# A change to a kernel

A Trainium2 kernel in Tile. Each change is traced through the code before it is run; then its result is given, and at the end why.

## The inputs

From the reference program:

~~~python
kernel_name = 'mk_gnn_ffn_d2_gnn_r32_b5c84f'
~~~

The reference program's inputs, by name, type and shape:

~~~text
x: float32 [10000, 512]
src: int32 [5000]
dst: int32 [5000]
edge_type_2: int32 [5000]
edge_weight1: float32 [5000, 1]
L0_gnn_basis1: float32 [30, 512, 512]
L0_gnn_att1: float32 [2, 30]
L0_gnn_gate_w1: float32 [2, 512, 1]
L0_gnn_root1: float32 [512, 512]
L0_gnn_bias1: float32 [512]
L0_gnn_basis2: float32 [30, 512, 512]
L0_gnn_att2: float32 [2, 30]
L0_gnn_gate_w2: float32 [2, 512, 1]
L0_gnn_root2: float32 [512, 512]
L0_gnn_bias2: float32 [512]
L0_ffn_gate_w: float32 [512, 16]
L0_ffn_w1: float32 [16, 512, 64]
L0_ffn_b1: float32 [16, 64]
L0_ffn_w2: float32 [16, 64, 512]
L0_ffn_b2: float32 [16, 512]
L0_ffn_sw1: float32 [512, 64]
L0_ffn_sb1: float32 [64]
L0_ffn_sw2: float32 [64, 512]
L0_ffn_sb2: float32 [512]
L1_gnn_eps: float32 [4]
L1_gnn_We: float32 [4, 1, 512]
L1_gnn_be: float32 [4, 512]
L1_gnn_W1: float32 [4, 512, 512]
L1_gnn_b1: float32 [4, 512]
L1_gnn_gamma: float32 [4, 512]
L1_gnn_beta: float32 [4, 512]
L1_gnn_W2: float32 [4, 512, 512]
L1_gnn_b2: float32 [4, 512]
L1_ffn_w_up: float32 [64, 512]
L1_ffn_w_down: float32 [512, 64]
~~~

## The kernel

This version passes the check below. Parts that the changes do not touch are left out, as marked.

~~~python
from contextlib import ExitStack
import concourse.bass as bass
import concourse.tile as tile
from concourse import mybir
from concourse._compat import with_exitstack
from concourse.masks import make_identity
F32 = mybir.dt.float32
BF = mybir.dt.bfloat16
I32 = mybir.dt.int32
AF = mybir.ActivationFunctionType
OP = mybir.AluOpType
AX = mybir.AxisListType
PSUM = bass.MemoryType.PSUM
P = 128
N = 10000
D = 512
KC = D // P
E = 5000
ET = 40
# ... lines 20 to 25 stand in the diff
RELATIONS = 2
BASES = 30
EXPERTS = 16
H = 64
CAP = 625
CT = (CAP + P - 1) // P
LAYERS = 4
LN_EPS = 1e-5
BN_EPS = 1e-5
Q_EPS = 1e-5
ROUND = float(3 << 22)
def block_tiles(b):
    return [(a, min(P, N - (b * 4 + a) * P)) for a in range(4) if (b * 4 + a) * P < N]
def block_parts(b):
    tiles = block_tiles(b)
    full = sum(n == P for _, n in tiles)
    return [(P, 0, full)] + [(n, a, a + 1) for a, n in tiles if n < P]
def block_cols(b):
    return min(512, N - b * 512)
@with_exitstack
def gnn_ffn_kernel(ctx: ExitStack, tc: tile.TileContext, I, out, dram):
    nc = tc.nc
    consts = ctx.enter_context(tc.tile_pool(name="consts", bufs=1))
    xn_d = dram("xn_d", [N, D])
    r1_d = dram("r1_d", [N + SPARE, D])
    x1_d = dram("x1_d", [N + SPARE, D])
# ... lines 52 to 58 stand in the diff
    make_identity(nc, ident)
    row_i = consts.tile([P, P], I32, name="row_i")
    nc.gpsimd.iota(row_i, pattern=[[1, P]], base=0, channel_multiplier=0)
    col_i = consts.tile([P, 1], I32, name="col_i")
    nc.gpsimd.iota(col_i, pattern=[[0, 1]], base=0, channel_multiplier=1)
    irow = consts.tile([P, P], F32, name="irow")
    nc.vector.tensor_copy(irow, row_i)
    irow_b = consts.tile([P, P], BF, name="irow_b")
    nc.vector.tensor_copy(irow_b, row_i)
    ip = consts.tile([P, 1], F32, name="ip")
# ... lines 69 to 76 stand in the diff
    nc.vector.memset(ones, 1.0)
    last_p = consts.tile([P, 1], F32, name="last_p")
    nc.vector.tensor_scalar(last_p, ip, float(P - 1), None, op0=OP.is_equal)
    last_sel = consts.tile([P, P], F32, name="last_sel")
    nc.vector.tensor_scalar(last_sel, ones, last_p, None, op0=OP.mult)
    eps_t = consts.tile([P, 1], F32, name="eps_t")
    nc.vector.memset(eps_t, LN_EPS)
    def clear_spare(pool, d):
        a = SPARE // P
        zero = pool.tile([P, D], F32, name="zero")
        nc.gpsimd.memset(zero, 0.0)
        nc.sync.dma_start(
            d[N:, :].rearrange("(p a) d -> p a d", a=a),
            zero[:, None, :].to_broadcast([P, a, D]),
        )
    def rows_to(sb, d, b, store=False):
        for n, a0, a1 in block_parts(b):
            r0 = (b * 4 + a0) * P
            v = d[r0 : r0 + n * (a1 - a0), :].rearrange("(a p) d -> p a d", p=n)
            s = sb[:n, a0:a1, :]
            nc.sync.dma_start(v, s) if store else nc.sync.dma_start(s, v)
    def row_broadcast(pool, d, width, name):
        t = pool.tile([P, width], F32, name=name)
        nc.sync.dma_start(t, bass.AP(tensor=d.tensor, offset=d.offset, ap=[[0, P], [1, width]]))
        return t
    def load_square(pool, d, name):
        t = pool.tile([P, KC, D], F32, name=name)
        nc.sync.dma_start(t, d.rearrange("(k p) o -> p k o", p=P))
        return t
    evac = [0]
    def copy_out(dst, src):
        evac[0] += 1
        if evac[0] % 2:
            nc.scalar.copy(dst, src)
        else:
            nc.vector.tensor_copy(dst, src)
    def layernorm(small, dst, src, tiles, parts):
        st = small.tile([P, 4, 6], F32, name="ln_st")
        mv = small.tile([P, 4, 2], F32, name="ln_mv")
        rs = small.tile([P, 4], F32, name="ln_rs")
        for a, n in tiles:
            nc.vector.bn_stats(st[:n, a, :], src[:n, a, :])
            nc.vector.bn_aggr(mv[:n, a, :], st[:n, a, :])
        for n, a0, a1 in parts:
            nc.scalar.activation(rs[:n, a0:a1], mv[:n, a0:a1, 1], AF.Sqrt, bias=eps_t[:n], scale=1.0)
            nc.vector.reciprocal(rs[:n, a0:a1], rs[:n, a0:a1])
        for a, n in tiles:
            nc.vector.tensor_scalar(
                dst[:n, a, :], src[:n, a, :], mv[:n, a, 0:1], rs[:n, a : a + 1],
                op0=OP.subtract, op1=OP.mult,
            )
    def transposed(tp, pt, src, tiles, cols, name="xT"):
        xT = tp.tile([P, KC, 512], F32, name=name)
        for k in range(KC):
            ps = pt.tile([P, 512], F32, name="ps_t")
            for a, n in tiles:
                nc.tensor.transpose(
                    ps[:, a * P : a * P + n], src[:n, a, k * P : (k + 1) * P], ident[:n, :n]
                )
            copy_out(xT[:, k, :cols], ps[:, :cols])
        return xT
    def sort_edges(tag, key_d, partner_d, attr_d, table, wk, ps, keep):
# ... lines 139 to 152 left out
        own = wk.tile([P, ET], F32, name="own")
# ... lines 154 to 167 left out
        hits = wk.tile([P, ET, P], BF, name="hits")
# ... lines 169 to 180 left out
        stores = []
# ... lines 182 to 189 left out
        srt = keep.tile([P, ET, 4], F32, name=f"srt_{tag}")
        nc.sync.dma_start(srt, table.rearrange("(t p) c -> p t c", p=P))
        key = keep.tile([P, ET], F32, name=f"key_{tag}")
        nc.vector.tensor_copy(key, srt[:, :, 0])
        gidx = keep.tile([P, ET], I32, name=f"gidx_{tag}")
        nc.vector.tensor_copy(gidx, srt[:, :, 1])
        start = keep.tile([P, ET], F32, name=f"start_{tag}")
        ps_l = ps.tile([P, ET], F32, name="ps_s")
# ... lines 198 to 206 left out
        tno = irow[:, :ET]
        later = keep.tile([P, ET], F32, name=f"later_{tag}")
        nc.vector.tensor_tensor(later, start, tno, OP.is_lt)
        before = wk.tile([P, ET], F32, name="before")
        eq = wk.tile([P, P], F32, name="eq")
        for t in range(ET):
            ps_k = ps.tile([P, P], F32, name="ps_s")
            nc.tensor.transpose(ps_k, key[:, t : t + 1].to_broadcast([P, P]), ident)
            nc.vector.scalar_tensor_tensor(
                eq, ps_k, key[:, t : t + 1], below, op0=OP.is_equal, op1=OP.mult,
                accum_out=before[:, t : t + 1],
            )
        first = wk.tile([P, ET], F32, name="first")
        w = wk.tile([P, ET], F32, name="w_se")
        nc.vector.tensor_scalar(first, before, 0.0, None, op0=OP.is_equal)
        nc.vector.tensor_tensor(w, start, tno, OP.is_ge)
        nc.vector.tensor_mul(first, first, w)
        nc.vector.tensor_scalar(w, key, float(N), None, op0=OP.is_lt)
        nc.vector.tensor_mul(first, first, w)
        spare = wk.tile([P, ET], F32, name="spare")
        nc.vector.tensor_scalar(spare, tno, float(P), ip, op0=OP.mult, op1=OP.add)
        nc.vector.tensor_scalar(spare, spare, float(N), None, op0=OP.add)
        nc.vector.tensor_sub(w, key, spare)
        nc.vector.tensor_mul(w, w, first)
        nc.vector.tensor_add(w, w, spare)
        sidx = keep.tile([P, ET], I32, name=f"sidx_{tag}")
        nc.vector.tensor_copy(sidx, w)
        both = wk.tile([ET, 2], F32, name="both")
        for i, v in enumerate((key, start)):
            ps_f = ps.tile([P, ET], F32, name="ps_s")
            nc.tensor.matmul(ps_f[:ET, :1], lhsT=v, rhs=last_p, start=True, stop=True)
            nc.vector.tensor_copy(both[:, i : i + 1], ps_f[:ET, :1])
        f = wk.tile([ET, 4], F32, name="f_se")
        nc.vector.tensor_tensor(f[:, 0:1], both[:, 1:2], ip[:ET], OP.is_equal)
        nc.vector.tensor_scalar(f[:, 1:2], both[:, 0:1], float(N), None, op0=OP.is_lt)
        nc.vector.tensor_mul(f[:, 0:1], f[:, 0:1], f[:, 1:2])
        nc.vector.tensor_scalar(f[:, 2:3], ip[:ET], float(N + EDGE_SLOTS), None, op0=OP.add)
        nc.vector.tensor_sub(f[:, 3:4], both[:, 0:1], f[:, 2:3])
        nc.vector.tensor_mul(f[:, 3:4], f[:, 3:4], f[:, 0:1])
# ... lines 246 to 252 stand in the diff
        )
    def scatter_add(dst, idx, src):
        return nc.gpsimd.indirect_dma_start(
            out=dst, out_offset=bass.IndirectOffsetOnAxis(ap=idx, axis=0), in_=src, in_offset=None,
            compute_op=OP.add,
        )
    def relation_weights(basis, att_d, pool, stream, tag):
        att = row_broadcast(pool, att_d, RELATIONS * BASES, f"att_{tag}")
        ws = [pool.tile([P, KC, D], F32, name=f"w_{tag}_{r}") for r in range(RELATIONS)]
        for b in range(BASES):
            t = stream.tile([P, KC, D], F32, name="basis")
            nc.sync.dma_start(t, basis[b].rearrange("(k p) o -> p k o", p=P))
            for r in range(RELATIONS):
                c = att[:, r * BASES + b : r * BASES + b + 1]
                if b == 0:
                    nc.vector.tensor_scalar(ws[r], t, c, None, op0=OP.mult)
                else:
                    nc.vector.scalar_tensor_tensor(ws[r], t, c, ws[r], op0=OP.mult, op1=OP.add)
        return ws
    def rgcn_edges(tag, meta, src_d, relu, ws, gate_d, dst_d):
        with ExitStack() as s:
            fix = s.enter_context(tc.tile_pool(name=f"re_fix_{tag}", bufs=1))
            wk = s.enter_context(tc.tile_pool(name=f"re_wk_{tag}", bufs=3))
            pk = s.enter_context(tc.tile_pool(name=f"re_pk_{tag}", bufs=1, space=PSUM))
            pa = s.enter_context(tc.tile_pool(name=f"re_pa_{tag}", bufs=3, space=PSUM))
            po = s.enter_context(tc.tile_pool(name=f"re_po_{tag}", bufs=2, space=PSUM))
            gate = row_broadcast(fix, gate_d, RELATIONS * D, "gate")
            of_rel = fix.tile([P, ET, RELATIONS], F32, name="of_rel")
            nc.vector.tensor_scalar(of_rel[:, :, 0], meta["attr"], 0.0, None, op0=OP.is_equal)
            nc.vector.tensor_scalar(of_rel[:, :, 1], meta["attr"], 0.0, None, op0=OP.not_equal)
            ps_f = pk.tile([RELATIONS * ET, D], F32, name="ps_f")
            stores = []
            def through_weights(aT, m):
                ps_o = po.tile([P, D], F32, name="ps_o")
# ... lines 287 to 314 left out
                ps_k = pk.tile([P, P], F32, name="ps_k")
                nc.tensor.transpose(ps_k, kt.to_broadcast([P, P]), ident)
                same = wk.tile([P, RELATIONS, P], F32, name="same")
                over = wk.tile([P, RELATIONS, ET], F32, name="over")
# ... lines 319 to 331 left out
                    ps_a = pa.tile([P, 2, RELATIONS * P], F32, name="ps_a")
# ... lines 333 to 349 left out
                ps_a = pa.tile([P, 2, RELATIONS * P], F32, name="ps_a")
# ... lines 351 to 359 left out
    def rgcn_nodes(src_d, root, bias, dst_d, pools, norm_d=None, plus_d=None):
        ld, tp, small, pt, po = pools
        for b in range(NB):
            tiles, parts, cols = block_tiles(b), block_parts(b), block_cols(b)
            x = ld.tile([P, 4, D], F32, name="x_in")
# ... lines 365 to 382 left out
                ps_o = po.tile([P, D], F32, name="ps_o")
# ... lines 384 to 392 left out
    meta_pool = ctx.enter_context(tc.tile_pool(name="meta", bufs=1))
    with ExitStack() as s:
        wpool = s.enter_context(tc.tile_pool(name="w_rel1", bufs=1))
        with ExitStack() as n:
            ld = n.enter_context(tc.tile_pool(name="ld1", bufs=2))
            tp = n.enter_context(tc.tile_pool(name="tp1", bufs=2))
            fix = n.enter_context(tc.tile_pool(name="fix1", bufs=1))
            small = n.enter_context(tc.tile_pool(name="small1", bufs=3))
            wk = n.enter_context(tc.tile_pool(name="sort1", bufs=1))
            stream = n.enter_context(tc.tile_pool(name="stream1", bufs=2))
            pt = n.enter_context(tc.tile_pool(name="pt1", bufs=3, space=PSUM))
            po = n.enter_context(tc.tile_pool(name="po1", bufs=3, space=PSUM))
            ps = n.enter_context(tc.tile_pool(name="ps1", bufs=2, space=PSUM))
            clear_spare(fix, r1_d)
            root = load_square(fix, I["L0_gnn_root1"], "root")
            bias = row_broadcast(fix, I["L0_gnn_bias1"], D, "bias")
            rgcn_nodes(I["x"], root, bias, r1_d, (ld, tp, small, pt, po), norm_d=xn_d)
            by_src = sort_edges("s", I["src"], I["dst"], I["edge_type_2"], by_src_d, wk, ps, meta_pool)
            ws = relation_weights(I["L0_gnn_basis1"], I["L0_gnn_att1"], wpool, stream, "1")
        rgcn_edges("1", by_src, xn_d, False, ws, I["L0_gnn_gate_w1"], r1_d)
    with ExitStack() as s:
        wpool = s.enter_context(tc.tile_pool(name="w_rel2", bufs=1))
        with ExitStack() as n:
            ld = n.enter_context(tc.tile_pool(name="ld2", bufs=2))
            tp = n.enter_context(tc.tile_pool(name="tp2", bufs=2))
            fix = n.enter_context(tc.tile_pool(name="fix2", bufs=1))
            small = n.enter_context(tc.tile_pool(name="small2", bufs=3))
            wk = n.enter_context(tc.tile_pool(name="sort2", bufs=1))
            stream = n.enter_context(tc.tile_pool(name="stream2", bufs=2))
            pt = n.enter_context(tc.tile_pool(name="pt2", bufs=3, space=PSUM))
            po = n.enter_context(tc.tile_pool(name="po2", bufs=3, space=PSUM))
            ps = n.enter_context(tc.tile_pool(name="ps2", bufs=2, space=PSUM))
            clear_spare(fix, x1_d)
            root = load_square(fix, I["L0_gnn_root2"], "root")
            bias = row_broadcast(fix, I["L0_gnn_bias2"], D, "bias")
# ... lines 428 to 433 stand in the diff
        prob = fx.tile([P, NT, EXPERTS], F32, name="prob")
        nc.vector.memset(prob, -1.0)
        tok = fx.tile([P, EXPERTS, CT], I32, name="tok")
        score = fx.tile([P, EXPERTS, CT], F32, name="score")
        w1 = fx.tile([P, EXPERTS, KC, H], F32, name="w1")
        w2 = fx.tile([H + 1, EXPERTS, D], F32, name="w2")
        b1 = fx.tile([H, EXPERTS], F32, name="b1")
        hs = []
        for i in range(2):
            h = fx.tile([H + 1, 5 * P], F32, name=f"hs{i}")
            nc.vector.memset(h[H : H + 1, :], 1.0)
            hs.append(h)
        with ExitStack() as n:
            fix = n.enter_context(tc.tile_pool(name="ffn_fix", bufs=1))
            ld = n.enter_context(tc.tile_pool(name="ffn_ld", bufs=2))
            tp = n.enter_context(tc.tile_pool(name="ffn_tp", bufs=2))
            small = n.enter_context(tc.tile_pool(name="ffn_small", bufs=3))
            pt = n.enter_context(tc.tile_pool(name="ffn_pt", bufs=3, space=PSUM))
            pl = n.enter_context(tc.tile_pool(name="ffn_pl", bufs=2, space=PSUM))
            ph = n.enter_context(tc.tile_pool(name="ffn_ph", bufs=1, space=PSUM))
            po = n.enter_context(tc.tile_pool(name="ffn_po", bufs=2, space=PSUM))
# ... lines 455 to 463 left out
            for b in range(NB):
                tiles, parts, cols = block_tiles(b), block_parts(b), block_cols(b)
                x = ld.tile([P, 4, D], F32, name="x_in")
# ... lines 467 to 492 left out
                ps_h = ph.tile([H, 512], F32, name="ps_h")
# ... lines 494 to 500 left out
                    ps_o = po.tile([P, D], F32, name="ps_o")
# ... lines 502 to 506 left out
        with nc.allow_non_contiguous_dma(reason="small, once"):
# ... lines 508 to 511 left out
        with ExitStack() as n:
            wk = n.enter_context(tc.tile_pool(name="top_wk", bufs=1))
            oh = n.enter_context(tc.tile_pool(name="top_oh", bufs=3))
            pc = n.enter_context(tc.tile_pool(name="top_pc", bufs=2, space=PSUM))
            pr = n.enter_context(tc.tile_pool(name="top_pr", bufs=1, space=PSUM))
# ... lines 517 to 524 left out
                ps = pc.tile([P, EXPERTS], F32, name="ps_c")
# ... lines 526 to 545 left out
            tot = wk.tile(full, F32, name="tot")
# ... lines 547 to 553 left out
                    ps = pc.tile([P, 512], F32, name="ps_c")
# ... lines 555 to 566 left out
                    ps = pc.tile([P, 512], F32, name="ps_c")
# ... lines 568 to 577 left out
            part_i = wk.tile(full, I32, name="part_i")
            lo = wk.tile(full, BF, name="lo")
            hi = wk.tile(full, BF, name="hi")
# ... lines 581 to 594 left out
            ps_t = pr.tile([P, EXPERTS, 5, CT], F32, name="ps_t")
            for t in range(NT):
                at = oh.tile([P, EXPERTS, P], BF, name="at")
# ... lines 598 to 601 left out
                of = oh.tile([P, EXPERTS, CT], BF, name="of")
# ... lines 603 to 625 left out
        with ExitStack() as n:
            tp = n.enter_context(tc.tile_pool(name="ex_tp", bufs=2))
            wk = n.enter_context(tc.tile_pool(name="ex_wk", bufs=6))
            pt = n.enter_context(tc.tile_pool(name="ex_pt", bufs=3, space=PSUM))
            ph = n.enter_context(tc.tile_pool(name="ex_ph", bufs=2, space=PSUM))
            po = n.enter_context(tc.tile_pool(name="ex_po", bufs=3, space=PSUM))
            for e in range(EXPERTS):
                chunks = [(c, min(P, CAP - c * P)) for c in range(CT)]
                xT = tp.tile([P, KC, CT * P], F32, name="xT")
                for c, n_ in chunks:
                    x = wk.tile([P, D], F32, name="x_tok")
                    gather(x[:n_], xf_d, tok[:n_, e, c : c + 1])
                    ps = pt.tile([P, KC, P], F32, name="ps_t")
# ... lines 639 to 644 left out
                for c0, c1 in ((0, 512), (512, CAP)):
                    ps_h = ph.tile([H, 512], F32, name="ps_h")
                    for k in range(KC):
                        nc.tensor.matmul(
                            ps_h[:, : c1 - c0], lhsT=w1[:, e, k, :], rhs=xT[:, k, c0:c1],
                            start=k == 0, stop=k == KC - 1,
                        )
                    nc.scalar.activation(
                        h[:H, c0:c1], ps_h[:, : c1 - c0], AF.Gelu_apprx_tanh, bias=b1[:, e : e + 1], scale=1.0
                    )
                stores = []
                for c, n_ in chunks:
                    ps_y = po.tile([P, D], F32, name="ps_y")
                    nc.tensor.matmul(
                        ps_y[:n_], lhsT=h[:, c * P : c * P + n_], rhs=w2[:, e, :], start=True, stop=True
                    )
                    y = wk.tile([P, D], F32, name="y")
                    nc.vector.tensor_scalar(y[:n_], ps_y[:n_], score[:n_, e, c : c + 1], None, op0=OP.mult)
                    st = scatter_add(x2_d, tok[:n_, e, c : c + 1], y[:n_])
                    for o in stores:
                        tc.declare_no_dep(st.ins, o.ins, reason="an expert takes a token once")
                    stores.append(st)
    gx = ctx.enter_context(tc.tile_pool(name="gine_fix", bufs=1))
    one_eps = row_broadcast(gx, I["L1_gnn_eps"], LAYERS, "one_eps")
# ... lines 669 to 684 stand in the diff
            s_ = wk.tile([P, 4], F32, name=f"s_{name}")
            mag = wk.tile([P, flat_w.shape[1]], F32, name=f"mag_{name}")
            nc.vector.memset(s_[:, 0:1], 0.0)
            nc.vector.tensor_reduce(s_[:rows, 0:1], flat_w, AX.X, OP.add, apply_absolute_value=True)
            ps_s = ps.tile([P, 1], F32, name="ps_s")
            nc.tensor.matmul(ps_s, lhsT=ones, rhs=s_[:, 0:1], start=True, stop=True)
            nc.vector.tensor_scalar(s_[:, 1:2], ps_s, 1.0 / (H * D), Q_EPS, op0=OP.mult, op1=OP.max)
            nc.vector.reciprocal(s_[:, 2:3], s_[:, 1:2])
            nc.vector.tensor_scalar(mag[:rows], flat_w, s_[:rows, 2:3], ROUND, op0=OP.mult, op1=OP.add)
            nc.vector.tensor_scalar(mag[:rows], mag[:rows], ROUND, 1.0, op0=OP.subtract, op1=OP.min)
            nc.vector.tensor_scalar(flat_w, mag[:rows], -1.0, s_[:rows, 1:2], op0=OP.max, op1=OP.mult)
        up = wk.tile([H, D], F32, name="up")
        nc.sync.dma_start(up, I["L1_ffn_w_up"])
        ternary(up, H, "up")
        down = wk.tile([P, KC, H], F32, name="down")
        nc.sync.dma_start(down, I["L1_ffn_w_down"].rearrange("(k p) h -> p k h", p=P))
        ternary(down, P, "down")
        for k in range(KC):
            ps_u = ps.tile([P, P], F32, name="ps_u")
            nc.tensor.transpose(ps_u[:, :H], up[:, k * P : (k + 1) * P], ident[:H, :H])
            nc.vector.tensor_copy(upT[:, k, :], ps_u[:, :H])
# ... lines 706 to 767 stand in the diff
        sc = small.tile([P, 6], F32, name="f_sc")
        nc.vector.bn_stats(st[:n], x[:n])
        nc.vector.bn_aggr(mv[:n], st[:n])
        nc.scalar.activation(sc[:n, 0:1], mv[:n, 1:2], AF.Sqrt, bias=eps_t[:n], scale=1.0)
        nc.vector.reciprocal(sc[:n, 0:1], sc[:n, 0:1])
        q = wk.tile([P, D], F32, name="q")
        nc.vector.tensor_scalar(
            q[:n], x[:n], mv[:n, 0:1], sc[:n, 0:1], op0=OP.subtract, op1=OP.mult
        )
        def quantize(v, s_):
            nc.vector.tensor_reduce(s_[:, 0:1], v, AX.X, OP.max, apply_absolute_value=True)
            nc.vector.tensor_scalar(s_[:, 0:1], s_[:, 0:1], Q_EPS, None, op0=OP.max)
            nc.vector.reciprocal(s_[:, 0:1], s_[:, 0:1])
            nc.vector.tensor_scalar(s_[:, 0:1], s_[:, 0:1], 127.0, None, op0=OP.mult)
            nc.vector.reciprocal(s_[:, 1:2], s_[:, 0:1])
            nc.vector.tensor_scalar(v, v, s_[:, 0:1], ROUND, op0=OP.mult, op1=OP.add)
            nc.vector.tensor_scalar(v, v, ROUND, 127.0, op0=OP.subtract, op1=OP.min)
            nc.vector.tensor_scalar(v, v, -128.0, s_[:, 1:2], op0=OP.max, op1=OP.mult)
        quantize(q[:n], sc[:n, 1:3])
        ps_q = pt.tile([P, KC, P], F32, name="ps_q")
        for k in range(KC):
            nc.tensor.transpose(ps_q[:, k, :n], q[:n, k * P : (k + 1) * P], ident[:n, :n])
        qT = wk.tile([P, KC, P], F32, name="qT")
        nc.scalar.copy(qT[:, :, :n], ps_q[:, :, :n])
        ps_h = pm.tile([P, P], F32, name="ps_m")
        for k in range(KC):
            nc.tensor.matmul(
                ps_h[:n, :H], lhsT=qT[:, k, :n], rhs=upT[:, k, :], start=k == 0, stop=k == KC - 1
            )
        h = small.tile([P, H], F32, name="h")
        nc.vector.tensor_scalar(h[:n], ps_h[:n, :H], 0.0, ROUND, op0=OP.max, op1=OP.add)
        nc.vector.tensor_scalar(h[:n], h[:n], ROUND, 127.0, op0=OP.subtract, op1=OP.min)
        quantize(h[:n], sc[:n, 3:5])
        ps_g = pm.tile([P, P], F32, name="ps_m")
        nc.tensor.transpose(ps_g[:H, :n], h[:n], ident[:n, :n])
        hT = small.tile([H, P], F32, name="hT")
        nc.scalar.copy(hT[:, :n], ps_g[:H, :n])
# ... lines 805 to 843 stand in the diff
            nc.vector.reciprocal(sm[:, :, 2], sm[:, :, 2])
# ... lines 845 to 889 stand in the diff
    import concourse.bacc as bacc
    from concourse.bass_utils import run_bass_kernel_spmd
    nc = bacc.Bacc("TRN2", target_bir_lowering=False, num_devices=1)
    arrays, args = {}, {}
    for name, a in inputs.items():
        a = np.ascontiguousarray(a)
        arrays[f"in_{name}"] = a
        args[name] = nc.dram_tensor(f"in_{name}", a.shape, mybir.dt.from_np(a.dtype), kind="ExternalInput").ap()
    out = nc.dram_tensor("out_0", _OUT[0], mybir.dt.from_np(np.dtype(_OUT[1])), kind="ExternalOutput").ap()
    def dram(name, shape):
        return nc.dram_tensor(name, shape, F32, kind="Internal").ap()
    with tile.TileContext(nc) as tc:
        gnn_ffn_kernel(tc, args, out, dram)
    r = run_bass_kernel_spmd(nc, [arrays], core_ids=[0])
    return r.results[0]["out_0"]
~~~

## The check

Each version is built for the chip and then run in the instruction-level simulator with its race detector on. The run must end, and the outputs must be finite and agree with the reference within bounds. A version can fail by a data race, a semaphore race, a deadlock, NaN or inf, wrong values, a read of memory that it has not written, or a refusal by the build. The simulator fills memory that was never written with NaN and refuses most reads of bytes that still belong to an earlier tile. Tile gives a tile its slot at its first write; tiles of one tag take their slots in the order in which the code first writes them, while other ready work may be reordered; a deadlock over slots is found when the kernel is built.

## Change 1, to the kernel above

~~~diff
--- before.py
+++ after.py
@@ -20,6 +20,7 @@
 EP = E // ET
 SENT = 16000.0
 EDGE_SLOTS = ET * P
+EB = EDGE_SLOTS // 512
 SPARE = EDGE_SLOTS + P
 NT = (N + P - 1) // P
 NB = (N + 511) // 512
@@ -52,7 +53,8 @@
     xf_d = dram("xf_d", [N, D])
     x2_d = dram("x2_d", [N, D])
     xg_d = dram("xg_d", [N, D])
-    z_d = dram("z_d", [N + SPARE, D])
+    el_d = dram("el_d", [2 * NT * P, 1])
+    pos_d = dram("pos_d", [NT * P, 1])
     by_src_d = dram("by_src_d", [EDGE_SLOTS, 4])
     by_dst_d = dram("by_dst_d", [EDGE_SLOTS, 4])
     ident = consts.tile([P, P], F32, name="ident")
@@ -69,8 +71,10 @@
     nc.vector.tensor_copy(ip, col_i)
     below = consts.tile([P, P], F32, name="below")
     nc.vector.tensor_scalar(below, irow, ip, None, op0=OP.is_lt)
+    above = consts.tile([P, P], F32, name="above")
+    nc.vector.tensor_scalar(above, irow, ip, None, op0=OP.is_gt)
     above_b = consts.tile([P, P], BF, name="above_b")
-    nc.vector.tensor_scalar(above_b, irow, ip, None, op0=OP.is_gt)
+    nc.vector.tensor_copy(above_b, above)
     ones_b = consts.tile([P, P], BF, name="ones_b")
     nc.vector.memset(ones_b, 1.0)
     ones = consts.tile([P, P], F32, name="ones")
@@ -246,7 +250,145 @@
         nc.vector.tensor_add(f[:, 3:4], f[:, 3:4], f[:, 2:3])
         fidx = keep.tile([ET, 1], I32, name=f"fidx_{tag}")
         nc.vector.tensor_copy(fidx, f[:, 3:4])
-        return dict(key=key, gidx=gidx, sidx=sidx, start=start, later=later, fidx=fidx, attr=srt[:, :, 2])
+        return dict(
+            key=key, gidx=gidx, sidx=sidx, start=start, later=later, fidx=fidx, attr=srt[:, :, 2]
+        )
+    def place_nodes(meta, wk, ps, keep):
+        key = meta["key"]
+        tno = irow[:, :ET]
+        after = wk.tile([P, ET], F32, name="before")
+        eq = wk.tile([P, P], F32, name="eq")
+        for t in range(ET):
+            ps_k = ps.tile([P, P], F32, name="ps_s")
+            nc.tensor.transpose(ps_k, key[:, t : t + 1].to_broadcast([P, P]), ident)
+            nc.vector.scalar_tensor_tensor(
+                eq, ps_k, key[:, t : t + 1], above, op0=OP.is_equal, op1=OP.mult,
+                accum_out=after[:, t : t + 1],
+            )
+        rep = wk.tile([P, ET], F32, name="rep")
+        w = wk.tile([P, ET], F32, name="w_se")
+        nc.vector.tensor_scalar(rep, after, 0.0, None, op0=OP.is_equal)
+        nc.vector.tensor_tensor(w, meta["start"], tno, OP.is_ge)
+        nc.vector.tensor_mul(rep, rep, w)
+        nc.vector.tensor_scalar(w, key, float(N), None, op0=OP.is_lt)
+        nc.vector.tensor_mul(rep, rep, w)
+        kr = keep.tile([P, ET], F32, name="keyrep")
+        nc.vector.tensor_scalar(kr, key, 1.0, None, op0=OP.add)
+        nc.vector.tensor_mul(kr, kr, rep)
+        nc.vector.tensor_scalar(kr, kr, 1.0, None, op0=OP.subtract)
+        ki = wk.tile([P, ET], I32, name="ki")
+        part_i = wk.tile([P, ET], I32, name="kpart")
+        lo = wk.tile([P, ET], BF, name="klo")
+        hi = wk.tile([P, ET], BF, name="khi")
+        nc.vector.tensor_copy(ki, key)
+        nc.vector.tensor_scalar(part_i, ki, P - 1, None, op0=OP.bitwise_and)
+        nc.vector.tensor_copy(lo, part_i)
+        nc.vector.tensor_scalar(part_i, ki, 7, None, op0=OP.logical_shift_right)
+        nc.vector.tensor_copy(hi, part_i)
+        oh_lo = wk.tile([P, ET, P], BF, name="hits")
+        nc.vector.tensor_tensor(
+            oh_lo, irow_b[:, None, :].to_broadcast([P, ET, P]), lo[:, :, None].to_broadcast([P, ET, P]),
+            OP.is_equal,
+        )
+        oh_hi = wk.tile([P, ET, NT], BF, name="oh_hi")
+        nc.vector.tensor_tensor(
+            oh_hi, irow_b[:, None, :NT].to_broadcast([P, ET, NT]),
+            hi[:, :, None].to_broadcast([P, ET, NT]), OP.is_equal,
+        )
+        ps_c = ps.tile([P, P], F32, name="ps_s")
+        for t in range(ET):
+            nc.tensor.matmul(
+                ps_c[:NT], lhsT=oh_hi[:, t, :], rhs=oh_lo[:, t, :], start=t == 0, stop=t == ET - 1
+            )
+        nid = wk.tile([P, P], F32, name="nid")
+        nc.vector.tensor_scalar(nid, ip.to_broadcast([P, P]), float(P), None, op0=OP.mult)
+        nc.vector.tensor_add(nid, nid, irow)
+        free = wk.tile([P, P], F32, name="free")
+        incl = wk.tile([P, P], F32, name="incl")
+        rk = wk.tile([P, P], F32, name="rk")
+        nc.vector.tensor_scalar(free[:NT], ps_c[:NT], 0.0, None, op0=OP.is_equal)
+        nc.vector.tensor_scalar(rk[:NT], nid[:NT], float(N), None, op0=OP.is_lt)
+        nc.vector.tensor_mul(free[:NT], free[:NT], rk[:NT])
+        nc.vector.tensor_tensor_scan(incl[:NT], ones[:NT], free[:NT], 0.0, OP.mult, OP.add)
+        tot = wk.tile([P, 1], BF, name="tot_f")
+        nc.vector.tensor_copy(tot[:NT], incl[:NT, P - 1 : P])
+        ps_o = ps.tile([P, P], F32, name="ps_s")
+        nc.tensor.matmul(ps_o[:NT, :1], lhsT=above_b[:NT, :NT], rhs=tot[:NT], start=True, stop=True)
+        off = wk.tile([P, 1], F32, name="off_f")
+        nc.vector.tensor_copy(off[:NT], ps_o[:NT, :1])
+        nc.vector.tensor_sub(rk[:NT], incl[:NT], free[:NT])
+        nc.vector.tensor_scalar(rk[:NT], rk[:NT], off[:NT], None, op0=OP.add)
+        base = wk.tile([P, P], F32, name="pos_base")
+        nc.vector.tensor_scalar(base[:NT], rk[:NT], float(EDGE_SLOTS), None, op0=OP.add)
+        nc.sync.dma_start(pos_d.rearrange("(h l) o -> h (l o)", l=P), base[:NT])
+        nc.vector.tensor_scalar(nid[:NT], nid[:NT], float(NT * P), None, op0=OP.add)
+        nc.vector.tensor_sub(rk[:NT], rk[:NT], nid[:NT])
+        nc.vector.tensor_mul(rk[:NT], rk[:NT], free[:NT])
+        nc.vector.tensor_add(rk[:NT], rk[:NT], nid[:NT])
+        ps_t = ps.tile([P, P], F32, name="ps_s")
+        nc.tensor.transpose(ps_t[:, :NT], rk[:NT], ident[:NT, :NT])
+        el_i = wk.tile([P, NT], I32, name="el_i")
+        nc.vector.tensor_copy(el_i, ps_t[:, :NT])
+        node = wk.tile([P, NT], F32, name="node_no")
+        nc.vector.tensor_scalar(node, irow[:, :NT], float(P), ip, op0=OP.mult, op1=OP.add)
+        def scatter_words(d, idx, src, n):
+            stores = []
+            for t in range(n):
+                st = nc.gpsimd.indirect_dma_start(
+                    out=d, out_offset=bass.IndirectOffsetOnAxis(ap=idx[:, t : t + 1], axis=0),
+                    in_=src[:, t : t + 1], in_offset=None,
+                )
+                for o in stores:
+                    tc.declare_no_dep(st.ins, o.ins, reason="each has a row of its own")
+                stores.append(st)
+        none = wk.tile([P, 2 * NT], F32, name="none")
+        nc.gpsimd.memset(none, 0.0)
+        nc.sync.dma_start(el_d.rearrange("(p a) o -> p (a o)", p=P), none)
+        scatter_words(el_d, el_i, node, NT)
+        nr = wk.tile([P, ET], F32, name="nr")
+        nr_b = wk.tile([P, ET], BF, name="nr_b")
+        nc.vector.tensor_scalar(nr, rep, -1.0, 1.0, op0=OP.mult, op1=OP.add)
+        nc.vector.tensor_copy(nr_b, nr)
+        ps_n = ps.tile([P, P], F32, name="ps_s")
+        nc.tensor.matmul(ps_n[:, :ET], lhsT=ones_b, rhs=nr_b, start=True, stop=True)
+        per = wk.tile([P, ET], F32, name="per")
+        nc.vector.tensor_copy(per, ps_n[:, :ET])
+        cum = wk.tile([P, ET], F32, name="cum")
+        nc.vector.tensor_tensor_scan(cum, ones[:, :ET], per, 0.0, OP.mult, OP.add)
+        nc.vector.tensor_sub(cum, cum, per)
+        ps_m = ps.tile([P, P], F32, name="ps_s")
+        nc.tensor.matmul(ps_m[:, :ET], lhsT=above_b, rhs=nr_b, start=True, stop=True)
+        nc.vector.tensor_add(cum, cum, ps_m[:, :ET])
+        nc.vector.tensor_scalar(cum, cum, float(N - EDGE_SLOTS), None, op0=OP.add)
+        nc.vector.tensor_mul(cum, cum, nr)
+        fill_i = wk.tile([P, ET], I32, name="fill_i")
+        nc.vector.tensor_copy(fill_i, cum)
+        fill = wk.tile([P, NT], F32, name="fill")
+        for t in range(ET):
+            gather(fill[:, t : t + 1], el_d, fill_i[:, t : t + 1])
+        at = fill[:, :ET]
+        nc.vector.tensor_sub(w, key, at)
+        nc.vector.tensor_mul(w, w, rep)
+        nc.vector.tensor_add(at, at, w)
+        full = (N - EDGE_SLOTS) // P
+        rest = N - EDGE_SLOTS - full * P
+        with nc.allow_non_contiguous_dma(reason="small, once"):
+            nc.sync.dma_start(
+                fill[:, ET : ET + full], el_d[: full * P, :].rearrange("(t p) o -> p (t o)", p=P)
+            )
+            nc.sync.dma_start(fill[:rest, ET + full : NT], el_d[full * P : full * P + rest, :])
+        node_at = keep.tile([P, NT], I32, name="node_at")
+        nc.vector.tensor_copy(node_at[:, : NT - 1], fill[:, : NT - 1])
+        nc.vector.tensor_copy(node_at[:rest, NT - 1 :], fill[:rest, NT - 1 :])
+        slot = wk.tile([P, ET], F32, name="slot")
+        nc.vector.tensor_scalar(slot, tno, float(P), ip, op0=OP.mult, op1=OP.add)
+        scatter_words(pos_d, node_at, slot, ET)
+        gp = wk.tile([P, ET], F32, name="gp")
+        for t in range(ET):
+            gather(gp[:, t : t + 1], pos_d, meta["gidx"][:, t : t + 1])
+        gpos = keep.tile([P, ET], I32, name="gpos")
+        nc.vector.tensor_copy(gpos, gp)
+        return dict(meta, kr=kr, node_at=node_at, gpos=gpos)
     def gather(dst, src, idx):
         nc.gpsimd.indirect_dma_start(
             out=dst, out_offset=None, in_=src, in_offset=bass.IndirectOffsetOnAxis(ap=idx, axis=0)
@@ -428,6 +570,7 @@
             rgcn_nodes(r1_d, root, bias, x1_d, (ld, tp, small, pt, po), plus_d=I["x"])
             ws = relation_weights(I["L0_gnn_basis2"], I["L0_gnn_att2"], wpool, stream, "2")
             by_dst = sort_edges("d", I["dst"], I["src"], I["edge_weight1"].rearrange("e o -> (e o)"), by_dst_d, wk, ps, meta_pool)
+            by_dst = place_nodes(by_dst, wk, ps, meta_pool)
         rgcn_edges("2", by_src, r1_d, True, ws, I["L0_gnn_gate_w2"], x1_d)
     with ExitStack() as s:
         fx = s.enter_context(tc.tile_pool(name="moe_fix", bufs=1))
@@ -669,16 +812,15 @@
     nc.vector.tensor_scalar(one_eps, one_eps, 1.0, None, op0=OP.add)
     bn_eps = gx.tile([P, 1], F32, name="bn_eps")
     nc.vector.memset(bn_eps, BN_EPS)
-    cols4 = gx.tile([P, 3, LAYERS, KC], F32, name="cols4")
-    b1c, gac, bec = (cols4[:, i] for i in range(3))
+    cols4 = gx.tile([P, 4, LAYERS, KC], F32, name="cols4")
+    b1c, gac, bec, b2c = (cols4[:, i] for i in range(4))
     with nc.allow_non_contiguous_dma(reason="small, once"):
-        for t, n in ((b1c, "L1_gnn_b1"), (gac, "L1_gnn_gamma"), (bec, "L1_gnn_beta")):
+        for t, n in ((b1c, "L1_gnn_b1"), (gac, "L1_gnn_gamma"), (bec, "L1_gnn_beta"), (b2c, "L1_gnn_b2")):
             nc.sync.dma_start(t, I[n].rearrange("l (k p) -> p l k", p=P))
     upT = gx.tile([P, KC, H], F32, name="upT")
     downT = gx.tile([H, D], F32, name="downT")
     with ExitStack() as n:
         wk = n.enter_context(tc.tile_pool(name="q_wk", bufs=1))
-        clear_spare(wk, z_d)
         ps = n.enter_context(tc.tile_pool(name="q_ps", bufs=1, space=PSUM))
         def ternary(w, rows, name):
             flat_w = w if len(w.shape) == 2 else w.rearrange("p k h -> p (k h)")
@@ -706,62 +848,86 @@
             ps_d = ps.tile([P, P], F32, name="ps_d")
             nc.tensor.transpose(ps_d[:H, :], down[:, k, :], ident)
             nc.vector.tensor_copy(downT[:, k * P : (k + 1) * P], ps_d[:H, :])
-    with ExitStack() as n:
-        ld = n.enter_context(tc.tile_pool(name="g0_ld", bufs=3))
-        small = n.enter_context(tc.tile_pool(name="g0_small", bufs=3))
-        for b in range(NB):
-            tiles, parts = block_tiles(b), block_parts(b)
-            x = ld.tile([P, 4, D], F32, name="x_in")
-            rows_to(x, x2_d, b)
-            layernorm(small, x, x, tiles, parts)
-            rows_to(x, xg_d, b, store=True)
-            z = ld.tile([P, 4, D], F32, name="z0")
-            for n_, a0, a1 in parts:
-                nc.scalar.mul(z[:n_, a0:a1], x[:n_, a0:a1], one_eps[:n_, 0:1])
-            rows_to(z, z_d, b, store=True)
+    node_at = by_dst["node_at"]
     wl = ctx.enter_context(tc.tile_pool(name="gine_w", bufs=1))
-    def gine_edges(l):
-        with ExitStack() as s:
-            fix = s.enter_context(tc.tile_pool(name=f"ge_fix_{l}", bufs=1))
-            wk = s.enter_context(tc.tile_pool(name=f"ge_wk_{l}", bufs=4))
-            pk = s.enter_context(tc.tile_pool(name=f"ge_pk_{l}", bufs=2, space=PSUM))
-            pf = s.enter_context(tc.tile_pool(name=f"ge_pf_{l}", bufs=1, space=PSUM))
-            po = s.enter_context(tc.tile_pool(name=f"ge_po_{l}", bufs=3, space=PSUM))
-            we = row_broadcast(fix, I["L1_gnn_We"][l, 0], D, "we")
-            be = row_broadcast(fix, I["L1_gnn_be"][l], D, "be")
-            ps_f = pf.tile([ET, D], F32, name="ps_f")
-            stores = []
-            for t in range(ET):
-                kt = by_dst["key"][:, t : t + 1]
-                x = wk.tile([P, D], F32, name="x", bufs=6)
-                gather(x, xg_d, by_dst["gidx"][:, t : t + 1])
-                m = wk.tile([P, D], F32, name="m")
-                nc.vector.scalar_tensor_tensor(
-                    m, we, by_dst["attr"][:, t : t + 1], be, op0=OP.mult, op1=OP.add
-                )
-                nc.vector.tensor_add(m, m, x)
-                nc.scalar.activation(m, m, AF.Relu)
-                ps_k = pk.tile([P, P], F32, name="ps_k")
-                nc.tensor.transpose(ps_k, kt.to_broadcast([P, P]), ident)
-                same = wk.tile([P, P], F32, name="same")
-                nc.vector.tensor_scalar(same, ps_k, kt, None, op0=OP.is_equal)
-                over = wk.tile([P, ET], F32, name="over")
+    big = wl.tile([P, KC, N], F32, name="feat")
+    def block(k, b):
+        return big[:, k, b * 512 : b * 512 + block_cols(b)]
+    def gine_edge_tile(l, t, wk, px, ps_f, we, be):
+        kt = by_dst["key"][:, t : t + 1]
+        x = wk.tile([P, D], F32, name="x", bufs=4)
+        gather(x, xg_d, by_dst["gpos"][:, t : t + 1])
+        m = wk.tile([P, D], F32, name="m", bufs=2)
+        nc.vector.scalar_tensor_tensor(m, we, by_dst["attr"][:, t : t + 1], be, op0=OP.mult, op1=OP.add)
+        nc.vector.tensor_add(m, m, x)
+        nc.scalar.activation(m, m, AF.Relu)
+        ps_k = px.tile([P, P], F32, name="ps_x")
+        nc.tensor.transpose(ps_k, by_dst["kr"][:, t : t + 1].to_broadcast([P, P]), ident)
+        same = wk.tile([P, P], F32, name="same")
+        nc.vector.tensor_scalar(same, ps_k, kt, None, op0=OP.is_equal)
+        over = wk.tile([P, ET], F32, name="over")
+        nc.vector.tensor_scalar(
+            over, irow[:, :ET], by_dst["start"][:, t : t + 1], by_dst["later"][:, t : t + 1],
+            op0=OP.is_equal, op1=OP.mult,
+        )
+        ps_a = px.tile([P, KC, P], F32, name="ps_x")
+        for k in range(KC):
+            mk = m[:, k * P : (k + 1) * P]
+            nc.tensor.matmul(ps_a[:, k, :], lhsT=mk, rhs=same, start=True, stop=True)
+            nc.tensor.matmul(
+                ps_f[:, k, :], lhsT=mk, rhs=over, start=t == 0 and k == 0,
+                stop=t == ET - 1 and k == KC - 1, skip_group_check=True,
+            )
+        zt = big[:, :, t * P : (t + 1) * P]
+        nc.vector.scalar_tensor_tensor(zt, zt, one_eps[:, l : l + 1], ps_a, op0=OP.mult, op1=OP.add)
+    def gine_first(l, b, W1, pg, stats):
+        cols = block_cols(b)
+        scale = 1.0 if b < EB else one_eps[:, l : l + 1]
+        done = []
+        for fo in range(KC):
+            ps_h = pg.tile([P, 512], F32, name="ps_g")
+            for k in range(KC):
+                nc.tensor.matmul(
+                    ps_h[:, :cols], lhsT=W1[:, k, fo * P : (fo + 1) * P], rhs=block(k, b),
+                    start=k == 0, stop=k == KC - 1,
+                )
+            done.append(ps_h)
+        for fo in range(KC):
+            hb = block(fo, b)
+            nc.scalar.activation(hb, done[fo][:, :cols], AF.Identity, bias=b1c[:, l, fo : fo + 1], scale=scale)
+            nc.vector.bn_stats(stats[:, fo, b, :], hb)
+    def norm_relu(b, sm):
+        for fo in range(KC):
+            hb = block(fo, b)
+            nc.scalar.activation(hb, hb, AF.Relu, bias=sm[:, fo, 3:4], scale=sm[:, fo, 2:3])
+    def gine_second(l, b, W2, pg, px, rows):
+        tiles, cols = block_tiles(b), block_cols(b)
+        done = []
+        for fo in range(KC):
+            ps_x = pg.tile([P, 512], F32, name="ps_g")
+            for k in range(KC):
+                nc.tensor.matmul(
+                    ps_x[:, :cols], lhsT=W2[:, k, fo * P : (fo + 1) * P], rhs=block(k, b),
+                    start=k == 0, stop=k == KC - 1,
+                )
+            done.append(ps_x)
+        for fo in range(KC):
+            if fo % 2:
+                nc.scalar.activation(
+                    block(fo, b), done[fo][:, :cols], AF.Relu, bias=b2c[:, l, fo : fo + 1], scale=1.0
+                )
+            else:
                 nc.vector.tensor_scalar(
-                    over, irow[:, :ET], by_dst["start"][:, t : t + 1], by_dst["later"][:, t : t + 1],
-                    op0=OP.is_equal, op1=OP.mult,
-                )
-                nc.tensor.matmul(ps_f, lhsT=over, rhs=m, start=t == 0, stop=t == ET - 1)
-                ps_o = po.tile([P, D], F32, name="ps_o")
-                nc.tensor.matmul(ps_o, lhsT=same, rhs=m, start=True, stop=True)
-                o = wk.tile([P, D], F32, name="o")
-                nc.scalar.copy(o, ps_o)
-                st = scatter_add(z_d, by_dst["sidx"][:, t : t + 1], o)
-                for x_ in stores:
-                    tc.declare_no_dep(st.ins, x_.ins, reason="rows of other nodes")
-                stores.append(st)
-            f = fix.tile([ET, D], F32, name="f")
-            nc.vector.tensor_copy(f, ps_f)
-            scatter_add(z_d, by_dst["fidx"], f)
+                    block(fo, b), done[fo][:, :cols], b2c[:, l, fo : fo + 1], 0.0, op0=OP.add, op1=OP.max
+                )
+        x = rows.tile([P, 4, D], F32, name="x_rows")
+        for a, n in tiles:
+            ps_t = px.tile([P, D], F32, name="ps_x")
+            c0 = (b * 4 + a) * P
+            for k in range(KC):
+                nc.tensor.transpose(ps_t[:n, k * P : (k + 1) * P], big[:, k, c0 : c0 + n], ident)
+            copy_out(x[:n, a, :], ps_t[:n])
+        rows_to(x, xg_d, b, store=True)
     def feed_forward(wk, small, pt, pm, x, n):
         st = small.tile([P, 6], F32, name="f_st")
         mv = small.tile([P, 2], F32, name="f_mv")
@@ -805,39 +971,46 @@
         ps_o = pt.tile([P, D], F32, name="ps_q")
         nc.tensor.matmul(ps_o[:n], lhsT=hT[:, :n], rhs=downT, start=True, stop=True)
         nc.vector.tensor_add(x[:n], ps_o[:n], x[:n])
-    for l in range(LAYERS):
-        end = l == LAYERS - 1
-        W1 = load_square(wl, I["L1_gnn_W1"][l], "W1")
-        W2 = load_square(wl, I["L1_gnn_W2"][l], "W2")
-        gine_edges(l)
-        with ExitStack() as s:
-            hp = s.enter_context(tc.tile_pool(name=f"gh_{l}", bufs=1))
-            hT = hp.tile([P, KC, N], F32, name="hT_all")
-            stats = hp.tile([P, KC, NB, 6], F32, name="stats")
-            sm = hp.tile([P, KC, 4], F32, name="bn_sm")
-            b2 = row_broadcast(hp, I["L1_gnn_b2"][l], D, "b2")
+    stats = wl.tile([P, KC, NB, 6], F32, name="stats")
+    sm = wl.tile([P, KC, 4], F32, name="bn_sm")
+    order = list(range(EB, NB)) + list(range(EB))
+    with ExitStack() as s:
+        pg = s.enter_context(tc.tile_pool(name="pg", bufs=5, space=PSUM))
+        px = s.enter_context(tc.tile_pool(name="px", bufs=2, space=PSUM))
+        pf = s.enter_context(tc.tile_pool(name="pf", bufs=1, space=PSUM))
+        with ExitStack() as n:
+            ld = n.enter_context(tc.tile_pool(name="g0_ld", bufs=2))
+            small = n.enter_context(tc.tile_pool(name="g0_small", bufs=3))
+            for b in order:
+                tiles, parts = block_tiles(b), block_parts(b)
+                x = ld.tile([P, 4, D], F32, name="x_in")
+                for a, n_ in tiles:
+                    gather(x[:n_, a, :], x2_d, node_at[:n_, b * 4 + a : b * 4 + a + 1])
+                layernorm(small, x, x, tiles, parts)
+                rows_to(x, xg_d, b, store=True)
+                for k in range(KC):
+                    ps_t = px.tile([P, 512], F32, name="ps_x")
+                    for a, n_ in tiles:
+                        nc.tensor.transpose(
+                            ps_t[:, a * P : a * P + n_], x[:n_, a, k * P : (k + 1) * P], ident[:n_, :n_]
+                        )
+                    copy_out(block(k, b), ps_t[:, : block_cols(b)])
+        for l in range(LAYERS):
+            W1 = load_square(wl, I["L1_gnn_W1"][l], "W1")
+            W2 = load_square(wl, I["L1_gnn_W2"][l], "W2")
             with ExitStack() as n:
-                ld = n.enter_context(tc.tile_pool(name=f"gb_ld_{l}", bufs=1))
-                tp = n.enter_context(tc.tile_pool(name=f"gb_tp_{l}", bufs=1))
-                pt = n.enter_context(tc.tile_pool(name=f"gb_pt_{l}", bufs=3, space=PSUM))
-                po = n.enter_context(tc.tile_pool(name=f"gb_po_{l}", bufs=4, space=PSUM))
-                for b in range(NB):
-                    tiles, cols = block_tiles(b), block_cols(b)
-                    z = ld.tile([P, 4, D], F32, name="z_in")
-                    rows_to(z, z_d, b)
-                    zT = transposed(tp, pt, z, tiles, cols, name="zT")
-                    for fo in range(KC):
-                        ps_h = po.tile([P, 512], F32, name="ps_h")
-                        for k in range(KC):
-                            nc.tensor.matmul(
-                                ps_h[:, :cols], lhsT=W1[:, k, fo * P : (fo + 1) * P], rhs=zT[:, k, :cols],
-                                start=k == 0, stop=k == KC - 1,
-                            )
-                        hb = hT[:, fo, b * 512 : b * 512 + cols]
-                        nc.scalar.activation(
-                            hb, ps_h[:, :cols], AF.Identity, bias=b1c[:, l, fo : fo + 1], scale=1.0
-                        )
-                        nc.vector.bn_stats(stats[:, fo, b, :], hb)
+                wk = n.enter_context(tc.tile_pool(name=f"ge_wk_{l}", bufs=2))
+                we = row_broadcast(wk, I["L1_gnn_We"][l, 0], D, "we")
+                be = row_broadcast(wk, I["L1_gnn_be"][l], D, "be")
+                ps_f = pf.tile([P, KC, ET], F32, name="ps_f")
+                for i in range(EB):
+                    gine_first(l, EB + i, W1, pg, stats)
+                    for t in range(4 * i, 4 * i + 4):
+                        gine_edge_tile(l, t, wk, px, ps_f, we, be)
+                last = big[:, :, P - 1 : EDGE_SLOTS : P]
+                nc.vector.tensor_add(last, last, ps_f)
+            for b in range(EB):
+                gine_first(l, b, W1, pg, stats)
             for fo in range(KC):
                 nc.vector.bn_aggr(sm[:, fo, 0:2], stats[:, fo].rearrange("p b s -> p (b s)"))
             nc.scalar.activation(sm[:, :, 2], sm[:, :, 1], AF.Sqrt, bias=bn_eps, scale=1.0)
@@ -845,45 +1018,44 @@
             nc.vector.tensor_mul(sm[:, :, 2], sm[:, :, 2], gac[:, l, :])
             nc.vector.tensor_mul(sm[:, :, 3], sm[:, :, 0], sm[:, :, 2])
             nc.vector.tensor_sub(sm[:, :, 3], bec[:, l, :], sm[:, :, 3])
-            with ExitStack() as n:
-                wk = n.enter_context(tc.tile_pool(name=f"gc_wk_{l}", bufs=2))
-                small = n.enter_context(tc.tile_pool(name=f"gc_small_{l}", bufs=3))
-                po = n.enter_context(tc.tile_pool(name=f"gc_po_{l}", bufs=3, space=PSUM))
-                pt = n.enter_context(tc.tile_pool(name=f"gc_pt_{l}", bufs=3, space=PSUM))
-                pm = n.enter_context(tc.tile_pool(name=f"gc_pm_{l}", bufs=2, space=PSUM))
-                for b in range(NB):
-                    cols = block_cols(b)
-                    for fo in range(KC):
-                        hb = hT[:, fo, b * 512 : b * 512 + cols]
-                        nc.scalar.activation(
-                            hb, hb, AF.Relu, bias=sm[:, fo, 3:4], scale=sm[:, fo, 2:3]
-                        )
-                    for a, n_ in block_tiles(b):
-                        r0 = (b * 4 + a) * P
-                        ps_o = po.tile([P, D], F32, name="ps_o")
-                        for k in range(KC):
-                            nc.tensor.matmul(
-                                ps_o[:n_], lhsT=hT[:, k, r0 : r0 + n_], rhs=W2[:, k, :],
-                                start=k == 0, stop=k == KC - 1,
-                            )
-                        x = wk.tile([P, D], F32, name="x_new", bufs=3)
-                        nc.vector.tensor_add(x[:n_], ps_o[:n_], b2[:n_])
-                        if not end:
-                            nc.scalar.activation(x[:n_], x[:n_], AF.Relu)
-                            nc.sync.dma_start(xg_d[r0 : r0 + n_, :], x[:n_])
-                            z = wk.tile([P, D], F32, name="z_new", bufs=3)
-                            nc.gpsimd.tensor_scalar(
-                                z[:n_], x[:n_], one_eps[:n_, l + 1 : l + 2], None, op0=OP.mult
-                            )
-                            nc.sync.dma_start(z_d[r0 : r0 + n_, :], z[:n_])
-                        else:
-                            old = wk.tile([P, D], F32, name="x_old")
-                            nc.sync.dma_start(old[:n_], x2_d[r0 : r0 + n_, :])
-                            nc.vector.scalar_tensor_tensor(
-                                x[:n_], x[:n_], 0.0, old[:n_], op0=OP.max, op1=OP.add
-                            )
-                            feed_forward(wk, small, pt, pm, x, n_)
-                            nc.sync.dma_start(out[r0 : r0 + n_, :], x[:n_])
+            if l < LAYERS - 1:
+                with ExitStack() as n:
+                    rows = n.enter_context(tc.tile_pool(name=f"gr_{l}", bufs=2))
+                    for b in order:
+                        norm_relu(b, sm)
+                        gine_second(l, b, W2, pg, px, rows)
+    with ExitStack() as n:
+        wk = n.enter_context(tc.tile_pool(name="gc_wk", bufs=2))
+        small = n.enter_context(tc.tile_pool(name="gc_small", bufs=2))
+        po = n.enter_context(tc.tile_pool(name="gc_po", bufs=3, space=PSUM))
+        pt = n.enter_context(tc.tile_pool(name="gc_pt", bufs=3, space=PSUM))
+        pm = n.enter_context(tc.tile_pool(name="gc_pm", bufs=2, space=PSUM))
+        one = n.enter_context(tc.tile_pool(name="gc_one", bufs=1))
+        b2 = row_broadcast(one, I["L1_gnn_b2"][LAYERS - 1], D, "b2")
+        stores = []
+        for b in range(NB):
+            norm_relu(b, sm)
+            for a, n_ in block_tiles(b):
+                i = b * 4 + a
+                at = node_at[:n_, i : i + 1]
+                ps_o = po.tile([P, D], F32, name="ps_o")
+                for k in range(KC):
+                    nc.tensor.matmul(
+                        ps_o[:n_], lhsT=big[:, k, i * P : i * P + n_], rhs=W2[:, k, :],
+                        start=k == 0, stop=k == KC - 1,
+                    )
+                old = wk.tile([P, D], F32, name="x_old")
+                gather(old[:n_], x2_d, at)
+                x = wk.tile([P, D], F32, name="x_new", bufs=3)
+                nc.vector.tensor_add(x[:n_], ps_o[:n_], b2[:n_])
+                nc.vector.scalar_tensor_tensor(x[:n_], x[:n_], 0.0, old[:n_], op0=OP.max, op1=OP.add)
+                feed_forward(wk, small, pt, pm, x, n_)
+                st = nc.gpsimd.indirect_dma_start(
+                    out=out, out_offset=bass.IndirectOffsetOnAxis(ap=at, axis=0), in_=x[:n_], in_offset=None
+                )
+                for o in stores:
+                    tc.declare_no_dep(st.ins, o.ins, reason="rows of other nodes")
+                stores.append(st)
 _OUT = ((N, D), "float32")
 def kernel(**inputs):
     import numpy as np
~~~

### Trace

1. Hunks in order.
- `EB = EDGE_SLOTS // 512` = 10.
- `z_d` goes; `el_d` [20224,1] and `pos_d` [10112,1] arrive.
- `above` F32 is added (512 B), and `above_b` becomes a copy of it.
- `place_nodes`: PSUM tag `ps_s` (2 banks), tags in the sort2 pool, and kept `keyrep`, `node_at`, `gpos`. It is called after the second sort.
- `cols4` grows to 4 parts with `b2c`; `clear_spare(wk, z_d)` goes.
- Node-major z gives way to `feat` [P,4,10000], with `gine_edge_tile`, `gine_first`, `norm_relu` and `gine_second`. PSUM is `pg` 5, `px` 2, `pf` 1.
- The last layer's tail gathers `x2_d` and scatters into `out`.

2. Constants. NT=79, NB=20, ET=40. Blocks 0..9 hold columns 0..5119 and blocks 10..19 hold 5120..9999. `for i in range(EB)` gives `EB + i` = 10..19 and tiles 4i..4i+3: i=0 is 0..3, i=5 is 20..23, i=9 is 36..39. All are covered.

3. Does each node get exactly one position? `rep` is 1 for the last occurrence of a key in the tile where its run starts (`after` = 0, `start >= tno`, key < N), so each key present has one rep. With R reps, the free nodes number N−R. `rk` is the inclusive scan minus `free`, plus `off`; `above_b[p,m]` is m>p, so `off` sums earlier rows and `rk` is an exclusive rank. Ranks 0..4879 fill the tail. Non-rep slots take `cum + 4880`, where `cum` is an exclusive count, so the last is 4880+(5120−R)−1 = N−R−1. That is exactly the last free rank. A bijection.

4. Bounds. Used or invalid ids go to `nid + 10112`, at most 10111+10112 = 20223, inside 20224. `none` is [128,158], and 128·158 = 20224 words, so el_d is written throughout before the scatter. Reps have `cum * nr` = 0 and gather el_d[0], then `at + (key-at)*rep` replaces it. pos_d receives 79·128 words through `base[:NT]`, all finite.

5. `fill` columns: 0..39 gathered, 40..77 from the strided load (`full` = 38), and column 78 rows 0..15 (`rest` = 16). `node_at[:, :78]` and `node_at[:16, 78:]` copy only written bytes. The last tile has n = 10000−9984 = 16, and its users slice `[:n_]`. Closed.

6. Does `pos_d` agree with the layout? A tail node of rank r sits at 5120+r, which is `base`. A slot node is overwritten by t·128+p from `slot`. `base` is computed before `rk` and `nid` are changed. `gpos` reads after both writes. `declare_no_dep` removes edges only between scatters with distinct rows; the edge to the earlier plain DMA and the later gather's edges remain. The Trainium skill's GPSIMD/DMA rule that duplicate scatter indices lose data is met, since the bijection of step 3 gives unique rows. `gather` is defined below `place_nodes` but before the call.

7. Exactness: `lo` ≤127, and `hi` ≤78 for valid keys, exact in BF. If a padding key is 16000, hi is 125 and matches no column below 79; if it is 10000, the `nid < N` mask covers it. `tot` ≤128 is exact too. Scan operands follow state·1+free.

8. Aggregation. `ps_k[p,j]` = kr[j], and `same[e,j]` is key[e]==kr[j]; non-reps are −1 and match no key. `lhsT=mk, rhs=same` gives [feature, slot]. Only the rep slot receives the run's sum for its tile. A run crossing tiles ends its first tile at p=127, so its rep is slot 127; `over` sends later parts to column `start`. `last = big[:, :, P - 1 : EDGE_SLOTS : P]` is 127, 255, ..., 5119: 40 columns, matching ps_f [P,4,40]. This add precedes `gine_first` on b<10.

9. ps_f flags. Four k ranges share one bank (640 B). Does k=1 without start add to stale data? The PSUM page of the Trainium skill says a `first_mm` clears the bits of the whole bank on the quadrants written. `start=t == 0 and k == 0` writes 128 partitions, so all quadrants are cleared, and k=1..3 overwrite their disjoint columns. From t=1 all add. The four k matmuls at t=0 have the same inputs ready and are written k=0 first; matmuls complete in program order. For ps_a, each k is a complete start/stop group and needs no later add.

10. Slots. `gine_first` holds four ps_g of five and then drains them; the next block's first takes the fifth and the rest wait on activations that need only earlier matmuls. No cycle. `ps_k` frees at `same`, and `ps_a` at the zt op. PSUM totals 5+2+1 = 8; the final phase is 3+3+2 = 8 after the first group closes. One ps_x tile is at most 2048 B.

11. In-place work. All 16 matmuls of a block precede the writes to `block(fo, b)` because they sit in `done`. In `gine_second` the transposes read after the writes. The b≥10 factor (1+eps) is applied as `scale` on W1·x before b1, which is equivalent; b<10 has it in zt. zt has one PSUM input (ps_a). `last` has one PSUM input too. At l=3 `gine_second` is skipped, and the tail applies `norm_relu` once with the last `sm` and W2.

12. xg_d: stored in slot order by `rows_to`, gathered with `gpos`. The next layer's gathers read after the stores, ordered through xg_d's accesses, and stores follow earlier gathers. Layer 0 gathers x2_d by `node_at`, normalises and fills every block of `big` before use.

13. SBUF in bytes. consts: 7·512+3·256+4·32 = 4480. meta: 2·1472+640 = 3584. gx: 32+32+256+1024+2048 = 3392. wl: 160000+16384+1920+64 = 178368. Sum 189824.
- g0 adds 16384+480 = 16864.
- ge_wk adds we/be 8192, x 8192, m 4096, same 1024, over 320 = 21824, total 211648.
- gr adds 16384.
- gc adds 4096+6144+4096+4096 = 18432, small 2·864 = 1728, b2 2048 = 22208, total 212032.
The limit near 208 KiB is 212992, so 960 B are spare. The old gc phase, with the tags of all its layers added together: 3968+2944+3328+16384+164032+27168 = 217824, and that version builds. The count therefore disagrees with a 212992 ceiling in the safe direction: the real ceiling is at least 217824, and the new peak lies below it.

14. sort2 adds roughly oh_hi 6320 B, about seven 512 B tiles and small ones; its total cannot be formed because sort lines are left out. `hits`, `before`, `eq`, `w_se` reuse tags whose previous readers have finished by then. Here `w_se` is read again after the el_d gathers, with no later tile of that tag.

15. The tail: `out` receives all 10000 rows once through `at`; x2_d is only read. Stores into out share no row, so their removed edges are safe. `feed_forward` is unchanged and `small` bufs=2 still covers its one tile per tag.

16. Weighing. No fault found. The riskiest new access is the shared-bank `ps_f` group, closed by `start=t == 0 and k == 0` on 128 partitions; next is tight SBUF, closed by the larger total of the earlier version. Remaining doubt lies in the sort2 space and in builder checks on one-word indirect transfers. The forecast is a pass.

Verdict before the run: it passes the check (chance of passing: 82 in 100).

### Result

The version passed the check.

## Why change 1 passed

A near version was refused by the build:

~~~text
ValueError: Not enough space for pool "gc_small" with 2.53125 kb per partition, max_allocated=0 in MemoryType.SB. There was 0.46875 kb per partition left
  Pool allocated at kernel.py:1026
  line 1070, in kernel: gnn_ffn_kernel(tc, args, out, dram)
~~~

From that version to this one:

~~~diff
--- before.py
+++ after.py
@@ -342,4 +342,7 @@
                     tc.declare_no_dep(st.ins, o.ins, reason="each has a row of its own")
                 stores.append(st)
+        none = wk.tile([P, 2 * NT], F32, name="none")
+        nc.gpsimd.memset(none, 0.0)
+        nc.sync.dma_start(el_d.rearrange("(p a) o -> p (a o)", p=P), none)
         scatter_words(el_d, el_i, node, NT)
         nr = wk.tile([P, ET], F32, name="nr")
@@ -1024,9 +1027,10 @@
     with ExitStack() as n:
         wk = n.enter_context(tc.tile_pool(name="gc_wk", bufs=2))
-        small = n.enter_context(tc.tile_pool(name="gc_small", bufs=3))
+        small = n.enter_context(tc.tile_pool(name="gc_small", bufs=2))
         po = n.enter_context(tc.tile_pool(name="gc_po", bufs=3, space=PSUM))
         pt = n.enter_context(tc.tile_pool(name="gc_pt", bufs=3, space=PSUM))
         pm = n.enter_context(tc.tile_pool(name="gc_pm", bufs=2, space=PSUM))
-        b2 = row_broadcast(wk, I["L1_gnn_b2"][LAYERS - 1], D, "b2")
+        one = n.enter_context(tc.tile_pool(name="gc_one", bufs=1))
+        b2 = row_broadcast(one, I["L1_gnn_b2"][LAYERS - 1], D, "b2")
         stores = []
         for b in range(NB):
~~~

The tightest place that a run exposes is SBUF in the last phase, where `big` (160000 B per partition) is still live in `wl`. In the near version `b2` came from `gc_wk` with `bufs=2` (4096 B) and `gc_small` had `bufs=3`. The message says `gc_small` needed 2.53125 kb (2592 B, 3·864) with 0.46875 kb (480 B) left.

Here `gc_small` has `bufs=2` (1728 B) and `b2` sits in `gc_one` with `bufs=1` (2048 B). Before the gc pools the near version had 22528 + 480 = 23008 B. This version takes 18432 + 1728 + 2048 = 22208 B, so 800 B remain. The rule, that a pool must fit in what is left, comes from the message. Either half alone is not run. By the same count, moving `b2` alone needs 18432 + 2592 + 2048 = 23072 B of 23008 and still fails (`gc_one`, opened last, would find 1984 B); `bufs=2` alone leaves 480 against 1728 and fails.

Values hold because the slots form a bijection, and because `start=t == 0 and k == 0` opens the shared `ps_f` bank over all 128 partitions. The PSUM page says that clears the whole bank's bits. The added clear of `el_d` through `none` is not run alone: the ranks gathered, up to N−R−1, are exactly those the scatter writes, so its need is not shown.

On a chip. No chip run of this version is shown, and a pass in the simulator leaves that open.

The trace in hindsight. Steps 3, 8 and 9 carry the correctness.

Step 13 is false where it says "so 960 B are spare": the message's numbers give 800 B. It is also false in "the real ceiling is at least 217824": the same count for the near version gives 189824 + 22528 + 480 = 212832. The old phase adds up to 217824 only with the tags of all its layers together; its pools are opened per layer, `z_new` (6144 B) is allocated only under `if not end` and `x_old`, `q` and `qT` only in the last layer, so its last layer takes 211680, below 212832. Step 16 closed the space risk on this inference, so that closure was wrong though the fit is real.

Step 14 is false in "about seven 512 B tiles": `nid`, `free`, `incl`, `rk` and `pos_base` make five. That count can be made from the printed diff; only the total of sort2 rests on left-out lines.

The pass settles the sort2 space and the builder's acceptance of one-word indirect transfers.

To carry over. When a change keeps a large SBUF tile live into a later phase, add up that phase's pools with their `bufs`, including a constant placed in a rotating pool. Do not close the sum on a ceiling inferred from another version's total.
